# A change to a kernel

A Trainium2 kernel in raw Bass. Each change is traced through the code before it is run; then its result is given, and at the end why.

## The inputs

The reference program's inputs, by name, type and shape:

~~~text
x: float32 [8, 128, 512]
ctx_4096: float32 [8, 128, 512]
L0_attn_w_in: float32 [1284, 512]
L0_attn_conv_w: float32 [768, 4]
L0_attn_conv_b: float32 [768]
L0_attn_A_log: float32 [4]
L0_attn_D: float32 [4]
L0_attn_dt_bias: float32 [4]
L0_attn_w_out: float32 [512, 512]
L0_attn_ln1_w: float32 [512]
L0_attn_ln2_w: float32 [512]
L0_attn_gate_w: float32 [1792, 512]
L0_attn_up_w: float32 [1792, 512]
L0_attn_down_w: float32 [512, 1792]
L0_ffn_W_up: float32 [512, 512]
L0_ffn_gate_w: float32 [4, 512]
L0_ffn_expert_bias: float32 [4]
L0_ffn_lora_A: float32 [4, 8, 512]
L0_ffn_lora_B: float32 [4, 512, 8]
~~~

## The kernel

This version passes the check below. Parts that the changes do not touch are left out, as marked.

~~~python
from contextlib import ExitStack
import concourse.bass as bass
from concourse import mybir
F32 = mybir.dt.float32
F32R = mybir.dt.float32r
U8 = mybir.dt.uint8
BF16 = mybir.dt.bfloat16
ALU = mybir.AluOpType
ACT = mybir.ActivationFunctionType
AX = mybir.AxisListType
LN_EXP = "natural_log_exp_and_others"
P = 128
D = 512
DC = D // P
B = 8
L = 128
TOK = B * L
HALF = TOK // 2
HB = B // 2
H = 4
INTER = 1792
NM = INTER // P
# ... lines 23 to 26 left out
CH = 1024
# ... lines 28 to 34 left out
N_GROUP = NM
# ... lines 36 to 42 left out
WD_SET = tuple(moving for _, moving in PRODUCTS)
# ... lines 44 to 47 left out
RAW_AT = 0
SETS_AT = RAW_AT + 2 * CH
STATION_AT = SETS_AT + N_SET * 2 * CH
SIDE_AT = STATION_AT + 7 * CH
ARENA = SIDE_AT + 4 * CH
# ... lines 53 to 72 left out
def base_load(i):
    return wd_load(NM // 2) + i
def landed(n):
    return 16 * sum(raw_slot(i) == raw_slot(n) for i in range(n + 1))
def made(g, n):
    return SEQ.index((g, n)) + 1
def group_made(g):
    return max(made(g, n) for n in range(7))
def build(nc, x, ctx, ctxT, wstream, conv_w, conv_b, a_log, d_skip, dt_bias, ln1_w, ln2_w,
          gate_lora, expert_bias, lora_b, out):
    es = ExitStack()
    with es:
        def sb(name, shape, dt=F32):
            return es.enter_context(nc.sbuf_tensor(name, shape, dt))
        def sem(name):
            return es.enter_context(nc.semaphore(name))
        arena = -(-nc.sbuf_base // 32) * 32
        sb("arena", [P, 4 * ARENA], U8)
        def at(name, word, shape, dt=F32):
            return nc.alloc_sbuf_tensor_at(name, shape, dt, offset=arena + 4 * word)
        sets_t = at("sets", SETS_AT, [P, N_SET * 2 * CH], F32R)
        setsS = sets_t[:, :].rearrange("p (m s c n) -> p m s c n", m=N_SET, s=2, c=2)
        wdS = sets_t[:, :].rearrange("p (m s n) -> p m s n", m=N_SET, s=2)
        colsT = sets_t[:, B22 * 2 * CH:B22 * 2 * CH + 2 * 2 * DC * HALF] \
            .rearrange("p (b s c t) -> p b s c t", b=2, s=2, c=DC)
        sets = at("sets_f32", SETS_AT, [P, N_SET * 2 * CH])[:, :] \
            .rearrange("p (m s c n) -> p m s c n", m=N_SET, s=2, c=2)
        station_t = at("station", STATION_AT, [P, 2 * 2 * NM * P], F32R)
        groupS = station_t[:, :].rearrange("p (b s n) -> p b s n", b=2, s=2)
        hidS = groupS
        yS = station_t[:, 0:3 * CH].rearrange("p (b s n) -> p b s n", b=3, s=2)
        ringS = station_t[:, 3 * CH:7 * CH].rearrange("p (b s n) -> p b s n", b=2, s=2)
        side_t = at("side", SIDE_AT, [P, 4 * CH], F32R)
        sideS = side_t[:, :].rearrange("p (s n) -> p s n", s=2)
        side = at("side_f32", SIDE_AT, [P, 4 * CH])
        raw = at("raw", RAW_AT, [P, RAW, CH])
# ... lines 109 to 116 stand in the diff
        u2u3 = (tmp[:, 6 * D:7 * D], side[:, 4 * D:5 * D])
        u4 = (side[:, 5 * D:6 * D], side[:, 6 * D:7 * D])
        c22 = (side[:, 2 * D:3 * D], side[:, 3 * D:4 * D])
        szT = big[:, 0:4096].rearrange("p (h t) -> p h t", h=H)
        lb = big[0:3 * E * RANK, 0:D]
        cT = big[:, 4096:8192].rearrange("p (h t) -> p h t", h=H)
        xT = big[:, 8192:9216]
        bT = big[:, 9216:10240]
        dI = big[:, 10240:10752].rearrange("p (h q) -> p h q", h=H)
        dec = big[:, 10752:11776].rearrange("p (b h q) -> p b h q", b=2, h=H)
        negcs = big[0:H, 11776:12800]
        spare = big[:, 12800:13312].bitcast(BF16)
        sq_out = spare[:, 0:D]
        future = spare[:, D:2 * D].rearrange("p (h q) -> p h q", h=H)
        ln2r = big[:, 13824:14336]
        hid = big[:, :].rearrange("p (t n) -> p t n", t=B)
        hn = tmp[:, 0:1024].rearrange("p (b n) -> p b n", b=2)
        acc = tmp[:, 1024:2048].rearrange("p (b n) -> p b n", b=2)
        ln1row = acc[0:1, 0, :]
        dt_row = tmp[0:H, 2048:3072]
        sel = tmp[0:H, 3072:3584].rearrange("p (h q) -> p h q", h=H)
        u1 = tmp[:, 0:512]
        u2 = tmp[:, 512:1536].rearrange("p (b n) -> p b n", b=2)
        u3 = tmp[:, 1536:2048]
        qT = tmp[:, 2048:2560]
# ... lines 142 to 148 stand in the diff
        idle = dec[:, 0, 0:2, :].bitcast(BF16)
        xb = sb("xb", [P, 2, P + 2 * H])
        ident = sb("ident", [P, P])
        identb = sb("identb", [P, P], BF16)
        ones = sb("ones", [H, P])
        small = sb("small", [P, 23])
        epsc = small[:, 0:1]
        onec = small[:, 1:2]
        cw = sb("cw", [P, N_CONV, 4])
        cb = sb("cb", [P, N_CONV])
        dsk = small[:, 5:5 + H]
        dtb = small[0:H, 2:3]
        alog = small[0:H, 3:4]
        expa = small[0:H, 4:5]
        ga = sb("ga", [P, DC, E + E * RANK])
        zmT = sb("zmT", [3 * E * RANK, P], F32R)
        lbS = sb("lbS", [3 * E * RANK, D], F32R)
        eb = sb("eb", [P, E])
        codes = sb("codes", [P, E])
        ssq = sb("ssq", [P, 2, B])
        rst = sb("rst", [P, 2, B])
        mv = small[:, 17:23].rearrange("p (k s) -> p k s", k=3)
        lrs = small[:, 9:12]
        sm = small[:, 12:15]
        gm = small[:, 15:17]
        LN1_BANK = 7
        bank = [es.enter_context(nc.psum_tensor(f"bank{i}", [P, D], F32)) for i in range(8)]
        x_in = [sem(f"x_in{t}") for t in range(B)]
        const_in, taps_in = sem("const_in"), sem("taps_in")
        ln1_in, ln1_ps = sem("ln1_in"), sem("ln1_ps")
        raw_in = [sem(f"raw_in{i}") for i in range(RAW)]
        ctx_in = [sem(f"ctx_in{i}") for i in range(2)]
        stored = sem("stored")
        pool_setup = sem("pool_setup")
        zm_clear = sem("zm_clear")
        vec_setup = sem("vec_setup")
        idle_ok = sem("idle_ok")
        expa_ok = sem("expa_ok")
        w_hi = sem("w_hi")
        w0_hi, w0_lo, dt_lo = sem("w0_hi"), sem("w0_lo"), sem("dt_lo")
        w_lo = sem("w_lo")
        sq1, lr1, rs1, hn1 = sem("sq1"), sem("lr1"), sem("rs1"), sem("hn1")
        hT_ps, hT_hi, hT_lo = sem("hT_ps"), sem("hT_hi"), sem("hT_lo")
        ip_done, z_done = sem("ip_done"), sem("z_done")
        sp_rest, sp_sum, sp_abs, sp_relu, sp_exp, sp_ln = sem("sp_rest"), sem("sp_sum"), sem("sp_abs"), sem("sp_relu"), sem("sp_exp"), sem("sp_ln")
        dt_ok, a_ok, cs_ok = sem("dt_ok"), sem("a_ok"), sem("cs_ok")
        cv_init, cv_tap, cv_done = sem("cv_init"), sem("cv_tap"), sem("cv_done")
        s1_done, xb_ok, dec_exp = sem("s1_done"), sem("xb_ok"), sem("dec_exp")
        att_ok, attd_ok, y_ps, y_gated = sem("att_ok"), sem("attd_ok"), sem("y_ps"), sem("y_gated")
        y_hi, y_lo = sem("y_hi"), sem("y_lo")
        op_done, h_ok, hx_ok = sem("op_done"), sem("h_ok"), sem("hx_ok")
        sq2, lr2, rs2, hn2 = sem("sq2"), sem("lr2"), sem("rs2"), sem("hn2")
        h2_ps, h2_hi, h2_lo = sem("h2_ps"), sem("h2_hi"), sem("h2_lo")
        gu_done, sg_ok, hid_ok = sem("gu_done"), sem("sg_ok"), sem("hid_ok")
        h2_f32, t_lo_last = sem("h2_f32"), sem("t_lo_last")
        t_step, t_f32, t_hi, t_lo = sem("t_step"), sem("t_f32"), sem("t_hi"), sem("t_lo")
        g_sum, g_hi, g_lo = sem("g_sum"), sem("g_hi"), sem("g_lo")
        st_done, st_p1, st_u2, st_u4, st_u3 = sem("st_done"), sem("st_p1"), sem("st_u2"), sem("st_u4"), sem("st_u3")
        st_c22, st_c12, st_c21, st_c11 = sem("st_c22"), sem("st_c12"), sem("st_c21"), sem("st_c11")
        consumed = (st_p1, st_u2, st_c22, st_u3, st_c12, st_c21, st_c11)
        gate_ok, up11_ok, up_ok = sem("gate_ok"), sem("up11_ok"), sem("up_ok")
        wd_hi, wd_lo, wd_lo2 = sem("wd_hi"), sem("wd_lo"), sem("wd_lo2")
        bw_hi, bw_lo = sem("bw_hi"), sem("bw_lo")
        hid0_hi, hid0_lo = sem("hid0_hi"), sem("hid0_lo")
        lb_ok = sem("lb_ok")
        hid_hi, hid_lo, down_ps = sem("hid_hi"), sem("hid_lo"), sem("down_ps")
# ... lines 215 to 220 stand in the diff
        zmT_ps, zmT_ok, ffn_ps = sem("zmT_ps"), sem("zmT_ok"), sem("ffn_ps")
        block = es.enter_context(nc.Block())
        def tok(b):
            return bass.ts(b, L)
        def token_cols(t, part):
            return colsT[:, t // HB, part, :, bass.ts(t % HB, P)]
        def h2_sets(t):
            return slice(B12, B22 + 1) if t % 2 else slice(B11, B21 + 1)
        def h2_cols(t, part):
            return setsS[:, h2_sets(t), part, :, bass.ts(t // 2, P)]
        def h2_rows(t):
            if t < B - 2:
                first = T3 if t % 2 else T1
                return sets[:, first:first + 2, 0, :, bass.ts(2 if t < 2 else 3, P)]
            return tmp[:, bass.ds((4 + t - (B - 2)) * D, D)].rearrange("p (g c q) -> p g c q", g=2, c=2)
        def h2_bank(t):
            return 4 if t < B - 2 else t
        def h2_turned(t):
            return bank[h2_bank(t)][:, :].rearrange("p (g c q) -> p g c q", g=2, c=2)
        def classic(ab, odd, part, c):
            first = B12 if odd else B11
            return setsS[:, first + c // 2, part, c % 2, bass.ts(ab, HALF // 2)]
        def t_rows(i):
            return sets[:, T1:T4 + 1, 1, :, bass.ts(i, P)]
        def t_cols(i, part):
            return setsS[:, T1:T4 + 1, part, :, bass.ts(i, P)]
        def hid_block(m, odd):
            return hid.rearrange("p (i two) n -> p two i n", two=2)[:, odd, :, bass.ts(m, P)]
        def hid_half(m, ab):
            return hid[:, HB * ab:HB * (ab + 1), bass.ts(m, P)].rearrange("p (i two) n -> p two i n", two=2)
        def by_parity(ap):
            return ap.rearrange("p (two i n) -> p two i n", two=2, i=2)
        def product_bank(g, n):
            return bank[RING[SEQ.index((g, n)) % 8]][:, :]
        def wd(part, k):
            return wdS[:, WD_SET[k // 2], part, bass.ts(k % 2, D)]
        def half(hf):
            return bass.ts(hf, HALF)
        def blocks(ap):
# ... lines 260 to 265 stand in the diff
                sp.dma_start(raw[:, raw_slot(n), :], wstream[n]).then_inc(raw_in[raw_slot(n)], 16)
            def load_rows(t0, t1):
                for t in range(t0, t1):
                    sp.dma_start(rows[:, t, :], x[t]).then_inc(x_in[t], 16)
            load_rows(0, 1)
            sp.dma_start(ln1row, ln1_w.partition_broadcast(1)).then_inc(ln1_in, 16)
            load_rows(1, HB)
            load_chunk(0)
            load_chunk(1)
            load_rows(HB, HB + 2)
            for dst, src in ((alog[:, :], a_log), (dtb[:, :], dt_bias), (cw[:, :, :], conv_w), (cb[:, :], conv_b)):
                sp.dma_start(dst, src).then_inc(taps_in, 16)
            load_rows(HB + 2, B)
            load_chunk(2)
            for dst, src in ((dsk[:, :], d_skip.partition_broadcast(P)),
                             (ln2r, ln2_w.partition_broadcast(P)), (ga[:, :, :], gate_lora),
                             *((lb[bass.ts(i, E * RANK), :], lora_b) for i in range(3)),
                             (eb[:, :], expert_bias.partition_broadcast(P))):
                sp.dma_start(dst, src).then_inc(const_in, 16)
            load_chunk(3)
            for n in range(RAW, LOOP_CHUNK):
                sp.wait_ge(w_lo, n - RAW + 1)
                load_chunk(n)
            for g in range(G0, N_GROUP):
                n = group_load(g)
                if n < LOOP_CHUNK + 2:
                    sp.wait_ge(w_lo, n - 1)
                elif n < LOOP_CHUNK + RAW:
                    sp.wait_ge(gu_done, 4)
                    sp.wait_ge(t_f32, HB)
                else:
                    sp.wait_ge(g_sum, 4 * (g - RAW - G0 + 1))
                    sp.wait_ge(g_lo, 4 * (g - RAW - G0) + 2)
                first = LOOP_CHUNK + 3 * (g // 2 - 1) + 1
                sp.dma_start(raw[:, raw_slot(n), :].rearrange("p (a n) -> p a n", a=2),
                             wstream[first:first + 2, :, bass.ts(g % 2, D)].rearrange("a p n -> p a n")) \
# ... lines 302 to 307 left out
            for j in range(NM // 2):
# ... lines 309 to 315 left out
            for i in range(2):
                n = base_load(i)
                wait_wd_lo(sp, NM // 2 - RAW + i)
                sp.dma_start(raw[:, raw_slot(n), :], wstream[LOOP_CHUNK + 3 * (NM // 2 - 1) + 1 + i]) \
                    .then_inc(raw_in[raw_slot(n)], 16)
            for t in range(B):
                sp.wait_ge(hid_lo, t + 1)
                if t >= 2:
                    sp.wait_ge(ctx_in[t % 2], 32 * (t // 2))
                keyT, key = context(t)
                sp.dma_start(keyT, ctxT[t]).then_inc(ctx_in[t % 2], 16)
                sp.dma_start(key, ctx[t]).then_inc(ctx_in[t % 2], 16)
            sp.wait_ge(stored, 16 * B)
        @block.gpsimd
        def _(pool):
# ... lines 331 to 345 left out
            def lo_part(n, dst, hi):
                pool.wait_ge(w_hi, n + 1)
                pool.tensor_tensor(dst, raw[:, raw_slot(n), :], hi.bitcast(F32), ALU.subtract).then_inc(w_lo, 1)
            for q in range(2):
                q_ = bass.ts(q, D)
                pool.wait_ge(w0_hi, q + 1)
                pool.tensor_tensor(ringS[:, 0, 1, q_], raw[:, raw_slot(0), q_], ringS[:, 0, 0, q_].bitcast(F32),
                                   ALU.subtract).then_inc(w0_lo, 1)
# ... lines 354 to 359 left out
            for n in range(1, IN_CHUNKS):
                lo_part(n, ringS[:, n % 2, 1, :], ringS[:, n % 2, 0, :])
                if n == 2:
# ... lines 363 to 366 left out
                    pool.tensor_tensor(lbS[third, :], lb[third, :], lbS[third, :].bitcast(F32), ALU.subtract) \
# ... lines 368 to 378 left out
            def t_low(i):
                pool.wait_ge(t_hi, i + 1)
                pool.tensor_tensor(t_cols(i, 1), t_rows(i), t_cols(i, 0).bitcast(F32), ALU.subtract).then_inc(t_lo, 1)
            skip(0)
            for i in range(2):
                lo_part(OUT_CHUNK + i, sideS[:, 1, bass.ts(i, CH)], sideS[:, 0, bass.ts(i, CH)])
# ... lines 385 to 393 left out
            def weight_sums(g):
# ... lines 395 to 404 left out
                pool.tensor_tensor(s3, a11, a21, ALU.subtract).then_inc(g_sum, 1)
                pool.wait_ge(g_sum, 4 * i + 1)
                pool.tensor_tensor(s2, s1, a11, ALU.subtract).then_inc(g_sum, 1)
                pool.wait_ge(g_sum, 4 * i + 3)
                pool.tensor_tensor(s4, a12, s2, ALU.subtract).then_inc(g_sum, 1)
# ... lines 410 to 415 left out
            def wd_low(j):
                n = wd_load(j)
                pool.wait_ge(wd_hi, j + 1)
                pool.tensor_tensor(wdS[:, WD_SET[j], 1, :], raw[:, raw_slot(n), :],
                                   wdS[:, WD_SET[j], 0, :].bitcast(F32), ALU.subtract).then_inc(wd_lo2, 1)
# ... lines 421 to 444 left out
        def three_pass(pe, ps, a_hi, a_lo, b_hi, b_lo, first, last):
            pe.matmul(ps, a_hi, b_lo, start=first, stop=False)
            pe.matmul(ps, a_hi, b_hi, start=False, stop=False)
            return pe.matmul(ps, a_lo, b_hi, start=False, stop=last)
        @block.tensor
        def _(pe):
# ... lines 451 to 457 left out
            def in_proj(n, parts=1, part=0):
# ... lines 459 to 466 left out
                pe.wait_ge(hT_lo, HB * hf + (part + 1) * HB // parts)
# ... lines 468 to 477 left out
                q = bass.ts(part, width)
                for c in range(DC):
                    if m == 0:
                        for s in (1, 0):
                            mm = pe.matmul(bank[IN_BANK[n]][:, bass.ts(part, width)], w[:, 0, bass.ts(c, P)],
                                           colsT[:, hf, s, c, q], start=(c == 0 and s == 1), stop=(c == DC - 1 and s == 0))
                        continue
                    mm = three_pass(pe, bank[IN_BANK[n]][:, bass.ts(part, width)], w[:, 0, bass.ts(c, P)],
                                    w[:, 1, bass.ts(c, P)], colsT[:, hf, 0, c, q], colsT[:, hf, 1, c, q],
                                    c == 0, c == DC - 1)
                if part == parts - 1:
# ... lines 489 to 520 left out
            def out_proj(b):
# ... lines 522 to 527 left out
                for c in range(DC):
                    mm = three_pass(pe, bank[2 + b % 2][:, :],
# ... lines 530 to 540 left out
            def half_block(par, ab, g, odd):
                for c in range(DC):
                    col = g * D + c * P
                    mm = three_pass(pe, bank[4 * par + 2 * ab + g][:, bass.ts(odd, HALF // 2)],
# ... lines 545 to 553 left out
            def keep_warm(count, bk, weights, values):
                for _ in range(count):
# ... lines 556 to 606 left out
            def strassen(g, n):
# ... lines 608 to 617 left out
                for c in range(2):
                    w = bass.ds(a * HALF_K + c * P, P)
                    mm = three_pass(pe, product_bank(g, n), groupS[:, buf, 0, w], groupS[:, buf, 1, w],
# ... lines 621 to 639 left out
            def down(t, par, seg, first_use, segs=SEGS):
# ... lines 641 to 650 left out
                        pe.wait_ge(ln_u[0], t - 1)
                for k in range(k0, k1):
                    if first_tile and k % 2 == 0:
                        if k // 2 in POOL_WD:
                            pe.wait_ge(wd_lo2, POOL_WD.index(k // 2) + 1)
                        else:
                            pe.wait_ge(wd_lo, k // 2 - sum(i < k // 2 for i in POOL_WD) + 1)
                    if first_tile and k == NM - 2:
                        pe.wait_ge(hid_lo, 1)
                    mm = three_pass(pe, bank[par][:, :], hidS[:, par, 0, bass.ts(k, P)],
                                    hidS[:, par, 1, bass.ts(k, P)], wd(0, k), wd(1, k), k == 0, k == NM - 1)
                if k1 == NM:
                    mm.then_inc(down_ps, 1)
            def turn_x1(t):
                pe.wait_ge(ln_out[0], t + 1)
                for c in range(DC):
                    mm = pe.transpose(bank[2][:, bass.ts(c, P)], u1[:, bass.ts(c, P)], ident[:, :])
                mm.then_inc(q_ps, 1)
            def turn_halves(t, src, ready, banks, done):
                pe.wait_ge(ready, t + 1)
                for c in range(DC):
                    mm = pe.transpose(bank[banks[c // 2]][:, bass.ts(c % 2, P)], src[:, bass.ts(c, P)], ident[:, :])
                    if c % 2 == 1:
                        mm.then_inc(done, 1)
            def attend(t, par, halves=False):
                pe.wait_ge(q_ok, t + 1)
                pe.wait_ge(ctx_in[par], 16 * (t + 2 - par))
                keyT, _ = context(t)
                for c in range(DC):
                    if halves and c == 2:
                        pe.wait_ge(q_ok, t + 2)
                    mm = pe.matmul(bank[4][:, 0:P], qT[:, bass.ts(c, P)], blocks(keyT)[:, c, :],
                                   start=(c == 0), stop=(c == DC - 1))
                mm.then_inc(sc_ps, 1)
            def turn_ex(t):
# ... lines 686 to 694 stand in the diff
                    mm = pe.transpose(bank[3][:, bass.ts(c, P)], u2[:, par, bass.ts(c, P)], ident[:, :])
                mm.then_inc(x2_ps, 1)
            def route(t, bk=7, halves=False):
                pe.wait_ge(x2_ok, t + 2 if halves else t + 1)
                for c in range(DC):
                    mm = pe.matmul(bank[bk][:, 0:E + E * RANK], x2T[:, bass.ts(c, P)], ga[:, c, :],
                                   start=(c == 0), stop=(c == DC - 1))
                mm.then_inc(route_ps, 1)
            def base(t, first_use=False, bk=6, halves=False):
                pe.wait_ge(x2_lo, t + 1)
                if first_use:
                    pe.wait_ge(bw_lo, 2)
                elif bk == 6:
                    pe.wait_ge(ln_u[2], t)
                for c in range(DC):
                    if halves and c == 2:
                        pe.wait_ge(x2_lo, t + 2)
                    q, k = bass.ts(c, P), bass.ts(c, D)
                    three_pass(pe, bank[bk][:, :], x2S[:, 0, q], x2S[:, 1, q], sideS[:, 0, k], sideS[:, 1, k],
                               c == 0, False)
            def turn_z(t):
                pe.wait_ge(zm_ok, t + 1)
                pe.transpose(bank[7][:, P:2 * P], zm, ident[:, :]).then_inc(zmT_ps, 1)
            def lora(t, bk=6):
                pe.wait_ge(zmT_ok, t + 1)
                pe.matmul(bank[bk][:, :], zmT[:, :], lbS[:, :], start=False, stop=True).then_inc(ffn_ps, 1)
            def tail(t, par, d=True, a=True, f=True, first_d=False, first_f=False):
                if d:
                    down(t, par, 0, first_d)
                if a:
                    turn_x1(t - 1)
                if f:
                    turn_x2(t - 2, par)
                if d:
                    down(t, par, 1, first_d)
# ... lines 730 to 784 left out
        def _(act):
            def hi_part(n, dst):
                act.wait_ge(raw_in[raw_slot(n)], landed(n))
                act.activation(dst, raw[:, raw_slot(n), :], ACT.Copy).then_inc(w_hi, 1)
# ... lines 789 to 811 left out
            def hi_of_hT(t):
                act.wait_ge(hT_ps, t + 1)
                act.activation(token_cols(t, 0), blocks(bank[t % 2][:, :]), ACT.Copy).then_inc(hT_hi, 1)
            def softplus_rest(hf):
                n = IN_ORDER.index((0, hf))
                act.wait_ge(ip_done, n + 1)
                act.activation(dt_row[:, half(hf)], bank[IN_BANK[n]][DT_LO:DT_LO + H, :], ACT.Copy).then_inc(sp_rest, 1)
# ... lines 819 to 842 left out
            def decay(b):
# ... lines 844 to 846 left out
                act.activation(xb[:, b % 2, :], bank[5][:, 0:P + 2 * H], ACT.Copy).then_inc(xb_ok, 1)
# ... lines 848 to 851 left out
            def hi_of_y(b):
                act.wait_ge(y_gated, b + 1)
                act.activation(yS[:, b % 3, 0, :], hn[:, b % 2, :], ACT.Copy).then_inc(y_hi, 1)
# ... lines 855 to 858 left out
            def hi_of_h2(b):
# ... lines 860 to 864 left out
                act.activation(h2_cols(b, 0), h2_turned(b), ACT.Copy).then_inc(h2_hi, 1)
            def f32_of_h2(b):
# ... lines 867 to 869 left out
                act.activation(h2_rows(b), h2_turned(b), ACT.Copy).then_inc(h2_f32, 1)
            def hi_of_t(i):
# ... lines 872 to 874 left out
                act.activation(t_cols(i, 0), t_rows(i), ACT.Copy).then_inc(t_hi, 1)
            act.preload_act_table_set(LN_EXP)
            def first_hi(q):
                q_ = bass.ts(q, D)
                act.wait_ge(raw_in[raw_slot(0)], 16)
                act.activation(ringS[:, 0, 0, q_], raw[:, raw_slot(0), q_], ACT.Copy).then_inc(w0_hi, 1)
# ... lines 881 to 922 left out
            act.preload_act_table_set(LN_EXP)
            decay(0)
            for i in range(2):
                hi_part(OUT_CHUNK + i, sideS[:, 0, bass.ts(i, CH)])
# ... lines 927 to 932 left out
            act.preload_act_table_set(LN_EXP)
# ... lines 934 to 960 left out
            def weight_hi(g):
# ... lines 962 to 969 left out
                act.activation(groupS[:, buf, 0, 0:D], raw[:, raw_slot(n), 0:D], ACT.Copy).then_inc(g_hi, 1)
                act.activation(groupS[:, buf, 0, D:D + HALF_K], raw[:, raw_slot(n), D + HALF_K:2 * D], ACT.Copy) \
                    .then_inc(g_hi, 1)
            def sums_hi(g):
                i, buf = g - G0, g % 2
                act.wait_ge(g_sum, 4 * (i + 1))
                act.activation(groupS[:, buf, 0, D + HALF_K:7 * HALF_K], sums, ACT.Copy).then_inc(g_hi, 1)
            def copy_p1(g):
# ... lines 978 to 983 left out
                act.activation(part1[buf], product_bank(g, P1), ACT.Copy).then_inc(st_p1, 1)
# ... lines 985 to 994 left out
            def wd_high(j):
                n = wd_load(j)
                act.wait_ge(raw_in[raw_slot(n)], landed(n))
                act.wait_ge(st_done, made(LAST_UP, j))
                act.activation(wdS[:, WD_SET[j], 0, :], raw[:, raw_slot(n), :], ACT.Copy).then_inc(wd_hi, 1)
            def bw_high(i):
                n = base_load(i)
                act.wait_ge(raw_in[raw_slot(n)], landed(n))
                act.activation(sideS[:, 0, bass.ts(i, CH)], raw[:, raw_slot(n), :], ACT.Copy).then_inc(bw_hi, 1)
            sg_classic(0, 0, 0)
            weight_hi(G0)
            sg_classic(1, 1, 0)
            sums_hi(G0)
            sg_classic(2, 0, 1)
            sg_classic(3, 1, 1)
            for g in range(G0, LAST_GATE):
                weight_hi(g + 1)
                copy_p1(g)
                sums_hi(g + 1)
                if g % 2 == 0:
                    gate_silu(g, 3, st_c22, c22[0])
                    gate_silu(g, 1, st_c12, u4[0])
                    gate_silu(g, 2, st_c21, u2u3[0])
                    gate_silu(g, 0, st_c11, part1[0])
            weight_hi(LAST_UP)
            copy_p1(LAST_GATE)
            sums_hi(LAST_UP)
            copy_p1(LAST_UP)
            wd_high(0)
            gate_silu(LAST_GATE, 3, st_c22, c22[0])
            wd_high(1)
            gate_silu(LAST_GATE, 1, st_c12, u4[0])
            wd_high(2)
            gate_silu(LAST_GATE, 2, st_c21, u2u3[0])
            act.wait_ge(st_done, group_made(LAST_GATE))
            act.wait_ge(up_ok, 3 * (NM // 2 - 2))
# ... lines 1031 to 1036 stand in the diff
            act.wait_ge(up11_ok, NM // 2 - 1)
            act.activation(hidS[:, 0, 0, (NM - 2) * P:NM * P], big[:, (NM - 2) * P:NM * P], ACT.Copy).then_inc(hid_hi, 1)
            wd_high(NM // 2 - 1)
            def split_hid(t, par, first_use=False):
                if not first_use:
                    act.wait_ge(down_ps, t - 1)
                act.activation(hidS[:, par, 0, :], big[:, bass.ds(t * (NM * P), NM * P)], ACT.Copy) \
                    .then_inc(hid_hi, 1)
            def rstd(i, t, slot=None):
                k = i if slot is None else slot
                act.wait_ge(ln_mv[i], t + 1)
                act.activation(lrs[:, k:k + 1], mv[:, k, 1:2], ACT.Ln, bias=epsc[:, :]).then_inc(ln_log[i], 1)
                act.wait_ge(ln_log[i], t + 1)
                act.activation(lrs[:, k:k + 1], lrs[:, k:k + 1], ACT.Exp, scale=-0.5).then_inc(ln_rs[i], 1)
            def store(t, u=u3):
                act.wait_ge(ln_out[2], t + 1)
                act.dma_start(out[bass.ds(t, 1)].rearrange("a p n -> (a p) n"), u).then_inc(stored, 16)
            def copy_q(t):
                act.wait_ge(q_ps, t + 1)
                act.activation(qT, bank[2][:, :], ACT.Copy).then_inc(q_ok, 1)
            def copy_x2(t):
                act.wait_ge(x2_ps, t + 1)
                act.activation(x2T, bank[3][:, :], ACT.Copy).then_inc(x2_ok, 1)
            def copy_halves(t, dst, ready, banks, done):
                for i in range(2):
                    act.wait_ge(ready, t + 1 + i)
                    act.activation(dst[:, bass.ts(i, 2 * P)], bank[banks[i]][:, 0:2 * P], ACT.Copy).then_inc(done, 1)
            def exp_scores(t):
                act.wait_ge(mx_ok, t + 1)
# ... lines 1066 to 1072 stand in the diff
            def tail(t, par, a=True, f=True, g=True, split=True, first_split=False):
                if a:
                    rstd(0, t - 1)
                if g:
                    rstd(2, t - 3)
                if split:
# ... lines 1079 to 1084 stand in the diff
                    store(t - 3)
                if a:
                    exp_scores(t - 1)
                if f:
# ... lines 1089 to 1095 stand in the diff
            bw_high(1)
            tail(1, 1, f=False, g=False)
            tail(2, 0, g=False)
            with act.Fori(1, B // 2 - 1) as j:
                tail(2 * j + 1, 1)
                tail(2 * j + 2, 0)
            last = B - 1
# ... lines 1103 to 1112 stand in the diff
            copy_z(last - 2)
            exp_scores(last)
            rstd(1, last)
            copy_halves(last, x2T, x2_ps, (3, 5), x2_ok)
            copy_z(last - 1)
            rstd(2, last - 2)
            store(last - 2)
            copy_z(last)
            rstd(2, last - 1)
            rstd(2, last, slot=0)
            store(last - 1, u1)
            store(last, u_last)
        @block.vector
        def _(v):
            v.memset(epsc[:, :], EPS)
            v.memset(idle, 0.0).then_inc(idle_ok, 1)
            v.memset(ones[:, :], 1.0)
            v.memset(onec[:, :], 1.0).then_inc(vec_setup, 1)
            def norm1(t):
                v.wait_ge(rs1, t + 1)
                if t >= 2:
                    v.wait_ge(hT_ps, t - 1)
                v.scalar_tensor_tensor(out=hn[:, t % 2, :], in0=rows[:, t, :], scalar=rst[:, 0, t:t + 1],
                                       in1=bank[LN1_BANK][:, :], op0=ALU.mult, op1=ALU.mult).then_inc(hn1, 1)
            def low(t, src, hi_ready, done):
                v.wait_ge(hi_ready, t + 1)
                v.tensor_tensor(token_cols(t, 1), blocks(src), token_cols(t, 0).bitcast(F32),
                                ALU.subtract).then_inc(done, 1)
            def low1(t):
                low(t, bank[t % 2][:, :], hT_hi, hT_lo)
            v.wait_ge(ln1_ps, 1)
            norm1(0)
            norm1(1)
            norm1(2)
            low1(0)
            norm1(3)
# ... lines 1149 to 1219 left out
            def low_y(b):
                v.wait_ge(y_hi, b + 1)
                v.tensor_tensor(yS[:, b % 3, 1, :], hn[:, b % 2, :], yS[:, b % 3, 0, :].bitcast(F32), ALU.subtract) \
                    .then_inc(y_lo, 1)
            def low_h2(b):
                v.wait_ge(h2_hi, b + 1)
                v.tensor_tensor(h2_cols(b, 1), h2_turned(b), h2_cols(b, 0).bitcast(F32), ALU.subtract).then_inc(h2_lo, 1)
            def token_sums(i):
# ... lines 1228 to 1230 left out
                v.tensor_tensor(f[:, 0, :, :], b12, b11, ALU.subtract).then_inc(t_step, 1)
                v.tensor_tensor(f[:, 2, :, :], b22, b12, ALU.subtract)
                v.wait_ge(t_step, 2 * i + 1)
                v.tensor_tensor(f[:, 1, :, :], b22, f[:, 0, :, :], ALU.subtract).then_inc(t_step, 1)
                v.wait_ge(t_step, 2 * i + 2)
                v.tensor_tensor(f[:, 3, :, :], f[:, 1, :, :], b21, ALU.subtract).then_inc(t_f32, 1)
# ... lines 1237 to 1271 left out
            def weight_lo(g):
                i, n, buf = g - G0, group_load(g), g % 2
                for k, (lo, hi) in enumerate(((0, D), (D, D + HALF_K))):
                    src = raw[:, raw_slot(n), 0:D] if k == 0 else raw[:, raw_slot(n), D + HALF_K:2 * D]
                    v.wait_ge(g_hi, 3 * i + k + 1)
                    v.tensor_tensor(groupS[:, buf, 1, lo:hi], src, groupS[:, buf, 0, lo:hi].bitcast(F32), ALU.subtract) \
                        .then_inc(g_lo, 1)
            def sums_lo(g, k):
                i, buf = g - G0, g % 2
                q = bass.ds(D + HALF_K + k * D, D)
# ... lines 1282 to 1284 left out
                v.tensor_tensor(groupS[:, buf, 1, q], sums[:, bass.ts(k, D)], groupS[:, buf, 0, q].bitcast(F32),
                                ALU.subtract).then_inc(g_lo, 1)
# ... lines 1287 to 1293 left out
            def wd_low(j):
                n = wd_load(j)
                v.wait_ge(wd_hi, j + 1)
                v.tensor_tensor(wdS[:, WD_SET[j], 1, :], raw[:, raw_slot(n), :],
                                wdS[:, WD_SET[j], 0, :].bitcast(F32), ALU.subtract).then_inc(wd_lo, 1)
            def bw_low(i):
                n = base_load(i)
                v.wait_ge(bw_hi, i + 1)
                v.tensor_tensor(sideS[:, 1, bass.ts(i, CH)], raw[:, raw_slot(n), :],
                                sideS[:, 0, bass.ts(i, CH)].bitcast(F32), ALU.subtract).then_inc(bw_lo, 1)
            hidden(0, 0, 0, 0)
            v.wait_ge(t_hi, HB)
            v.tensor_tensor(t_cols(HB - 1, 1), t_rows(HB - 1), t_cols(HB - 1, 0).bitcast(F32), ALU.subtract) \
# ... lines 1307 to 1334 left out
            def make_c21(g):
                combine(g, P4, u2u3[g % 2], u2u3[g % 2], st_c21, ALU.subtract)
# ... lines 1337 to 1363 left out
            v.tensor_tensor(hidS[:, 0, 1, 0:(NM - 2) * P], big[:, 0:(NM - 2) * P],
                            hidS[:, 0, 0, 0:(NM - 2) * P].bitcast(F32), ALU.subtract).then_inc(hid0_lo, 1)
# ... lines 1366 to 1370 left out
            v.tensor_tensor(hid_block(NM - 1, 0), blocks(sg[:, 2, :]), blocks(u2u3[1]), ALU.mult)
# ... lines 1372 to 1374 left out
            v.tensor_tensor(hidS[:, 0, 1, (NM - 2) * P:NM * P], big[:, (NM - 2) * P:NM * P],
                            hidS[:, 0, 0, (NM - 2) * P:NM * P].bitcast(F32), ALU.subtract).then_inc(hid_lo, 1)
            wd_low(5)
            wd_low(6)
            def split_hid(t, par):
                v.wait_ge(hid_hi, t + 1)
                v.tensor_tensor(hidS[:, par, 1, :], big[:, bass.ds(t * (NM * P), NM * P)],
                                hidS[:, par, 0, :].bitcast(F32), ALU.subtract).then_inc(hid_lo, 1)
# ... lines 1383 to 1388 left out
            def normed(i, t, u, slot=None):
                k = i if slot is None else slot
                v.wait_ge(ln_rs[i], t + 1)
                v.tensor_scalar(u, u, mv[:, k, 0:1], lrs[:, k:k + 1], ALU.subtract, ALU.mult).then_inc(ln_out[i], 1)
            def route(t, bk=7):
# ... lines 1394 to 1402 left out
                v.wait_ge(lg_step, 5 * t + 4)
                v.tensor_scalar(lg[:, 2, :], lg[:, 1, :], gm[:, 1:2], None, ALU.is_equal).then_inc(lg_step, 1)
                v.wait_ge(lg_step, 5 * t + 5)
                er = E * RANK
                z = zm[:, 3 * er:4 * er]
                v.tensor_tensor(z.rearrange("p (e r) -> p e r", e=E),
                                bank[bk][:, E:E + er].rearrange("p (e r) -> p e r", e=E),
                                lg[:, 2, :].unsqueeze(2).broadcast_to([P, E, RANK]), ALU.mult).then_inc(z_step, 1)
                v.wait_ge(z_step, 2 * t + 1)
                v.tensor_copy(zm[:, 0:4 * er].rearrange("p (a b r) -> p a b r", a=2, b=2)[:, :, 0, :].bitcast(F32R),
                              z.unsqueeze(1).broadcast_to([P, 2, er])).then_inc(z_step, 1)
                v.wait_ge(z_step, 2 * t + 2)
                v.tensor_tensor(zm[:, er:2 * er].bitcast(F32R), z, zm[:, 0:er], ALU.subtract).then_inc(zm_ok, 1)
            def add_mlp(t, par):
                v.wait_ge(down_ps, t + 1)
                v.tensor_tensor(u1, bank[par][:, :], rows[:, bass.ds(t, 1), :].rearrange("p a n -> p (a n)"),
                                ALU.add).then_inc(ln_u[0], 1)
            def add_ffn(t, par, u=u3, bk=6, stored_tiles=None):
                v.wait_ge(ffn_ps, t + 1)
                if stored_tiles is not None:
                    v.wait_ge(stored, 16 * stored_tiles)
                v.tensor_tensor(u, bank[bk][:, :], u2[:, par, :], ALU.add).then_inc(ln_u[2], 1)
            def split_x2(t):
                v.wait_ge(x2_ok, t + 1)
                v.tensor_copy(x2S[:, 0, :], x2T).then_inc(x2_hi, 1)
                v.wait_ge(x2_hi, t + 1)
                v.tensor_tensor(x2S[:, 1, :], x2T, x2S[:, 0, :].bitcast(F32), ALU.subtract).then_inc(x2_lo, 1)
            def split_halves(t):
                for i in range(2):
                    src = x2T[:, bass.ts(i, 2 * P)]
                    v.wait_ge(x2_ok, t + 1 + i)
                    v.tensor_copy(x2S[:, 0, bass.ts(i, 2 * P)], src).then_inc(x2_hi, 1)
                    v.wait_ge(x2_hi, t + 1 + i)
                    v.tensor_tensor(x2S[:, 1, bass.ts(i, 2 * P)], src, x2S[:, 0, bass.ts(i, 2 * P)].bitcast(F32),
                                    ALU.subtract).then_inc(x2_lo, 1)
# ... lines 1438 to 1443 stand in the diff
                v.wait_ge(rinv_ok, t + 1)
                v.wait_ge(pv_ps, t + 1)
                v.scalar_tensor_tensor(out=u2[:, par, :], in0=bank[5][:, :], scalar=sm[:, 2:3], in1=u1,
                                       op0=ALU.mult, op1=ALU.add).then_inc(ln_u[1], 1)
            def tail(t, par, a=True, f=True, g=True, split=True, first_g=False):
                if a:
                    add_mlp(t - 1, 1 - par)
                    moments(0, t - 1, u1)
                if g:
                    add_ffn(t - 3, 1 - par, stored_tiles=None if first_g else t - 3)
                    moments(2, t - 3, u3)
                if a:
                    normed(0, t - 1, u1)
                if g:
                    normed(2, t - 3, u3)
                if f:
# ... lines 1460 to 1467 stand in the diff
                    add_attention(t - 1, 1 - par)
                    moments(1, t - 1, u2[:, 1 - par, :])
                    normed(1, t - 1, u2[:, 1 - par, :])
            v.wait_ge(zm_clear, 1)
            tail(0, 0, a=False, f=False, g=False)
            bw_low(0)
            bw_low(1)
            tail(1, 1, f=False, g=False)
            tail(2, 0, g=False)
            tail(3, 1, first_g=True)
            tail(4, 0)
            with v.Fori(2, B // 2 - 1) as j:
                tail(2 * j + 1, 1)
                tail(2 * j + 2, 0)
            last = B - 1
            add_mlp(last - 1, 0)
            moments(0, last - 1, u1)
            add_ffn(last - 3, 0, stored_tiles=last - 3)
            moments(2, last - 3, u3)
            normed(0, last - 1, u1)
# ... lines 1488 to 1493 stand in the diff
            add_mlp(last, 1)
            moments(0, last, u1)
# ... lines 1496 to 1502 stand in the diff
            moments(1, last, u2[:, 1, :])
            normed(1, last, u2[:, 1, :])
            route(last - 1)
            split_halves(last)
            normed(2, last - 2, u3)
            route(last, bk=1)
            add_ffn(last - 1, 0, u=u1)
            moments(2, last - 1, u1)
            add_ffn(last, 1, u=u_last, bk=0)
            moments(2, last, u_last, slot=0)
            normed(2, last - 1, u1)
            normed(2, last, u_last, slot=0)
def kernel(**inputs):
    import numpy as np
    from concourse import bacc
    from concourse.bass_utils import run_bass_kernel_spmd
    get = {k.replace("L0_", ""): np.asarray(v) for k, v in inputs.items()}
    def stationary(wT):
        return wT.reshape(DC, P, -1, P).transpose(2, 1, 0, 3).reshape(-1, P, D)
    w_inT = get["attn_w_in"].T
    inner = H * P
    dt_block = np.zeros((D, P), w_inT.dtype)
    dt_block[:, 0:H] = w_inT[:, 2 * inner + 2 * P:]
    in_blocks = stationary(np.concatenate([dt_block, w_inT[:, inner:2 * inner + 2 * P], w_inT[:, 0:inner],
                                           np.zeros((D, P), w_inT.dtype)], axis=1))
    gate, up = (stationary(get[k].T) for k in ("attn_gate_w", "attn_up_w"))
    def pairs(blocks):
        return blocks.reshape(-1, 2, P, D).transpose(0, 2, 1, 3).reshape(-1, P, CH)
    w_in = pairs(in_blocks)
    w_gu = np.concatenate([gate, up], axis=2)
    w_out, w_down, w_base = (pairs(get[k].T.reshape(-1, P, D)) for k in ("attn_w_out", "attn_down_w", "ffn_W_up"))
    ring = np.concatenate([w_gu, w_base])
    loop = [c for j in range(NM // 2) for c in (w_down[j], ring[2 * j + 2], ring[2 * j + 3])]
    wstream = np.concatenate([w_in, w_out, ring[0:2], np.stack(loop)])
    gate_lora = np.concatenate([get["ffn_gate_w"], get["ffn_lora_A"].reshape(E * RANK, D)]).T
# ... lines 1538 to 1558 left out
~~~

## The check

Each version is built for the chip and then run in the instruction-level simulator with its race detector on. The run must end, and the outputs must be finite and agree with the reference within bounds. A version can fail by a data race, a semaphore race, a deadlock, NaN or inf, wrong values, a read of memory that it has not written, or a refusal by the build. The simulator fills memory that was never written with NaN and refuses most reads of bytes that still belong to an earlier tile.

## Change 1, to the kernel above

~~~diff
--- before.py
+++ after.py
@@ -109,8 +109,13 @@
         rawS = at("rawS", RAW_AT, [P, RAW * CH], F32R)
         x2S = rawS[:, CH:2 * CH].rearrange("p (s n) -> p s n", s=2)
         rows = sb("rows", [P, B, D])
+        big_at = -(-nc.sbuf_base // 32) * 32
         big = sb("big", [P, NM * TOK])
+        keyS = nc.alloc_sbuf_tensor_at("keyS", [P, NM * TOK], F32R, offset=big_at)
+        tmp_at = -(-nc.sbuf_base // 32) * 32
         tmp = sb("tmp", [P, 7 * D])
+        exS = (nc.alloc_sbuf_tensor_at("ex_hi", [P, P], F32R, offset=tmp_at + 4 * 3200),
+               at("ex_lo", RAW_AT + 2 * CH, [P, P], F32R))
         sums = side[:, 0:CH]
         sg = tmp[:, 0:4 * D].rearrange("p (k n) -> p k n", k=4)
         part1 = (tmp[:, 4 * D:5 * D], tmp[:, 5 * D:6 * D])
@@ -142,7 +147,6 @@
         u_last = qT
         x2T = tmp[:, 2560:3072]
         ex = tmp[:, 3072:3200]
-        exT = tmp[:, 3200:3328]
         zm = tmp[:, 3328:3456]
         stats = tmp[:, 3456:3474].rearrange("p (k s) -> p k s", k=3)
         lg = tmp[:, 3488:3488 + 3 * E].rearrange("p (k e) -> p k e", k=3)
@@ -215,6 +219,7 @@
         ln_u, ln_st, ln_mv, ln_log, ln_rs, ln_out = (
             [sem(f"ln{i}_{what}") for i in (1, 2, 3)] for what in ("u", "st", "mv", "log", "rs", "out"))
         q_ps, q_ok, sc_ps, mx_ok, ex_ok = sem("q_ps"), sem("q_ok"), sem("sc_ps"), sem("mx_ok"), sem("ex_ok")
+        exT_lo, key_hi, key_lo = sem("exT_lo"), sem("key_hi"), sem("key_lo")
         rinv_ok, exT_ps, exT_ok, pv_ps = sem("rinv_ok"), sem("exT_ps"), sem("exT_ok"), sem("pv_ps")
         x2_ps, x2_ok, x2_hi, x2_lo = sem("x2_ps"), sem("x2_ok"), sem("x2_hi"), sem("x2_lo")
         route_ps, lg_step, z_step, zm_ok = sem("route_ps"), sem("lg_step"), sem("z_step"), sem("zm_ok")
@@ -260,6 +265,8 @@
             return ap.rearrange("p (c q) -> p c q", c=DC)
         def context(t):
             return (big[:, bass.ds(t * (NM * P), D)], big[:, bass.ds(t * (NM * P) + D, D)])
+        def key_part(t, part):
+            return keyS[:, bass.ds(t * (NM * P) + (1 if part else 2) * D, D)]
         @block.sync
         def _(sp):
             def load_chunk(n):
@@ -686,9 +693,10 @@
                 pe.wait_ge(ex_ok, t + 1)
                 pe.transpose(bank[4][:, P:2 * P], ex, ident[:, :]).then_inc(exT_ps, 1)
             def mix(t):
-                pe.wait_ge(exT_ok, t + 1)
-                _, key = context(t)
-                pe.matmul(bank[5][:, :], exT, key, start=True, stop=True).then_inc(pv_ps, 1)
+                pe.wait_ge(exT_lo, t + 1)
+                pe.wait_ge(key_lo, t + 1)
+                three_pass(pe, bank[5][:, :], exS[0][:, :], exS[1][:, :], key_part(t, 0), key_part(t, 1),
+                           True, True).then_inc(pv_ps, 1)
             def turn_x2(t, par):
                 pe.wait_ge(ln_out[1], t + 1)
                 for c in range(DC):
@@ -1031,6 +1039,7 @@
             act.wait_ge(up11_ok, NM // 2 - 2)
             act.activation(hidS[:, 0, 0, 0:(NM - 2) * P], big[:, 0:(NM - 2) * P], ACT.Copy).then_inc(hid0_hi, 1)
             gate_silu(LAST_GATE, 0, st_c11, part1[0])
+            act.preload_act_table_set(LN_EXP)
             wd_high(3)
             wd_high(4)
             wd_high(5)
@@ -1066,7 +1075,10 @@
                 act.activation(ex, bank[4][:, 0:P], ACT.Exp, bias=sm[:, 0:1], accum_out=sm[:, 1:2]) \
                     .then_inc(ex_ok, 1)
                 act.wait_ge(exT_ps, t + 1)
-                act.activation(exT, bank[4][:, P:2 * P], ACT.Copy).then_inc(exT_ok, 1)
+                act.activation(exS[0][:, :], bank[4][:, P:2 * P], ACT.Copy).then_inc(exT_ok, 1)
+            def key_high(t, par):
+                act.wait_ge(ctx_in[par], 16 * (t + 2 - par))
+                act.activation(key_part(t, 0), context(t)[1], ACT.Copy).then_inc(key_hi, 1)
             def copy_z(t):
                 act.wait_ge(zmT_ps, t + 1)
                 act.activation(zmT[:, :], bank[7][0:3 * E * RANK, P:2 * P], ACT.Copy).then_inc(zmT_ok, 1)
@@ -1079,6 +1091,7 @@
                     split_hid(t + 1, 1 - par, first_split)
                 if a:
                     copy_q(t - 1)
+                    key_high(t - 1, 1 - par)
                 if f:
                     copy_x2(t - 2)
                 if g:
@@ -1089,7 +1102,6 @@
                     copy_z(t - 2)
                 if a:
                     rstd(1, t - 1)
-            act.preload_act_table_set(LN_EXP)
             act.wait_ge(up_ok, 3 * (NM // 2 - 1) - 1)
             tail(0, 0, a=False, f=False, g=False, first_split=True)
             bw_high(0)
@@ -1103,10 +1115,12 @@
             rstd(0, last - 1)
             rstd(2, last - 3)
             copy_q(last - 1)
+            key_high(last - 1, 0)
             copy_x2(last - 2)
             store(last - 3)
             exp_scores(last - 1)
             rstd(1, last - 1)
+            key_high(last, 1)
             rstd(0, last)
             copy_x2(last - 1)
             copy_halves(last, qT, q_ps, (2, 0), q_ok)
@@ -1438,6 +1452,14 @@
             def row_max(t):
                 v.wait_ge(sc_ps, t + 1)
                 v.tensor_reduce(sm[:, 0:1], bank[4][:, 0:P], AX.X, ALU.max, negate=True).then_inc(mx_ok, 1)
+            def key_low(t):
+                hi, lo = key_part(t, 0), key_part(t, 1)
+                v.wait_ge(key_hi, t + 1)
+                v.tensor_tensor(lo, context(t)[1], hi.bitcast(F32), ALU.subtract).then_inc(key_lo, 1)
+            def ex_low(t):
+                v.wait_ge(exT_ok, t + 1)
+                v.tensor_tensor(exS[1][:, :], bank[4][:, P:2 * P], exS[0][:, :].bitcast(F32), ALU.subtract) \
+                    .then_inc(exT_lo, 1)
             def add_attention(t, par):
                 v.wait_ge(ex_ok, t + 1)
                 v.reciprocal(sm[:, 2:3], sm[:, 1:2]).then_inc(rinv_ok, 1)
@@ -1460,8 +1482,11 @@
                     split_x2(t - 2)
                 if a:
                     row_max(t - 1)
+                    key_low(t - 1)
                 if split:
                     split_hid(t + 1, 1 - par)
+                if a:
+                    ex_low(t - 1)
                 if f:
                     route(t - 2)
                 if a:
@@ -1488,6 +1513,8 @@
             normed(2, last - 3, u3)
             split_x2(last - 2)
             row_max(last - 1)
+            key_low(last - 1)
+            ex_low(last - 1)
             add_attention(last - 1, 0)
             moments(1, last - 1, u2[:, 0, :])
             normed(1, last - 1, u2[:, 0, :])
@@ -1496,7 +1523,9 @@
             normed(0, last, u1)
             route(last - 2)
             row_max(last)
+            key_low(last)
             split_x2(last - 1)
+            ex_low(last)
             add_ffn(last - 2, 1, stored_tiles=last - 2)
             moments(2, last - 2, u3)
             add_attention(last, 1)
~~~

### Trace

1. Hunks in order.
- Allocation: `big_at` and `keyS` give `big` an F32R name. `tmp_at` and `exS[0]` name tmp words 3200..3327. `exS[1]` is 128 words at `RAW_AT + 2 * CH`.
- `exT` is removed.
- Semaphores `exT_lo`, `key_hi`, `key_lo` are added.
- `key_part(t, part)` gives columns 1024..1535 (part 0) or 512..1023 (part 1) of tile t's 1792-word block.
- PE `mix` becomes three passes into bank 5, with waits on `exT_lo` and `key_lo`.
- ScalarE: the table preload moves before `wd_high(3)`, `exp_scores` writes `exS[0]`, and `key_high` is added in `tail` and the epilogue.
- VectorE: `key_low` and `ex_low` are added in `tail` and the epilogue.

2. Aliases. `big` is NM*TOK = 14336 words and 8 tiles of 1792 make 14336. The last `key_part(7, 0)` ends at 12544 + 1536 = 14080, inside. Each base is rounded to 32 just before its `sb` call, the same formula as `arena`. Offset 4*3200 = 12800 bytes is a multiple of 4. `exS[0]` covers the old `exT` bytes exactly. `ex` ends at 3200 and `zm` starts at 3328, so it has no new neighbour.

3. Does `key_part(t, 0)` land on live `hid`? SP issues the context only after `sp.wait_ge(hid_lo, t + 1)`, and `key_high` waits `ctx_in[par]` at `16 * (t + 2 - par)`. For t=0 that is 32, t=1 par=1 gives 32, t=2 gives 64, t=6 gives 128, t=7 par=1 gives 128. Each tile adds 32 to its parity, so the values are full counts of both DMAs. For t=0, words 1024..1535 lie under (NM-2)*P = 1536, read by the `hid0_hi` and `hid0_lo` instructions, which precede the `hid_lo` increment just as they do for the keyT bytes. Closed.

4. The low part overwrites the key itself: out and in0 are the same 512 words. They match element for element, with no shifted overlap. ScalarE has finished reading the key when `v.wait_ge(key_hi, t + 1)` passes, and that wait carries the DMA arrival too. PE's `attend` reads columns 0..511 only, and `mix` no longer takes `key` from `context`. Both VectorE inputs are SBUF tensors starting at partition 0, the same quadrant, so the Trainium skill's VectorE hang condition is not met. Closed by `key_hi`.

5. Where is `exS[1]`? It sits at word 2048, which is also `SETS_AT`. `RAW` is left out, but four chunks are issued before `for n in range(RAW, LOOP_CHUNK)`, so RAW is 4 and raw slots 2 and 3 share the first set's bytes. `h2_sets` needs B22 = B12 + 1, and `colsT` starts at B22, so set 0 looks like B12, needed only until the classic blocks end. Waits `gu_done, 4` and `t_f32, HB` guard exactly the first loop loads into slots 2 and 3.

6. Can a weight in slot 2 still be live at the first `ex_low(0)`? That is in VectorE `tail(1, 1)`. Before it come VectorE's own `wd_low` calls and `bw_low(0)`, `bw_low(1)`, whose waits on `bw_hi` cover ScalarE reads and DMA arrival. Pool's `wd_low` reads are covered because `add_mlp(0, ...)` waits `down_ps` 1, and PE `down` waited on `wd_lo2` for those chunks. The base chunks are the last loads. `x2S` is words 1024..2047, ending just before `exS[1]`. `PRODUCTS`, which gives `WD_SET`, is left out, but wd chunks staged in slots 2 and 3 could not coexist with wd results in set 0. The write finds the bytes free.

7. PE operands. `three_pass(a_hi, a_lo, b_hi, b_lo)` receives exS[0], exS[1], part 0, part 1, in that order. All are F32R written under F32R names: exS[0] by `activation`, exS[1] by `tensor_tensor`, key parts likewise. The first pass uses start True, the last stop True, and the increment rides on the last matmul. Output is 512 fp32, one bank. No other group opens inside it.

8. Bank 4. `ex_low` reads columns P:2P on VectorE. ScalarE's copy ends before `exT_ok`, so the two readers do not meet. The next PE writes there are attend(t+1) and turn_ex(t+1). `mix(t)` waits `exT_lo` and PE matmuls go in program order. VectorE `add_attention(t)` waits `pv_ps` before `add_mlp(t+1)`, which feeds `q_ok` for attend(t+1). Thus attend(t+1) follows the read by dependence also. Only one `ex_low` input is PSUM, which is legal.

9. Reuse of exS. Act writes exS[0] for t+1 after `exT_ps` t+2, from turn_ex(t+1), which needs attend(t+1) and so mix(t) finished. VectorE writes exS[1] for t+1 after that. No write-after-read hole.

10. Waits in a middle trip, t=4. VectorE: row_max(3), key_low(3), split_hid(5), ex_low(3), route(2), add_attention(3). ScalarE: split_hid(5), copy_q(3), key_high(3), copy_x2(2), store(1), exp_scores(3), copy_z(2). `key_high(3)` needs hid_lo 4, given by split_hid(3) in tail(2). split_x2(2) needs copy_x2(2), behind key_high(3), already satisfiable. `ex_low(3)` needs turn_ex(3) on PE. If PE placed turn_z(2) before turn_ex(3), route(2) would be stuck behind ex_low(3). PE's order in lines 730 onward is left out. `base(2)` needs ln_u[2] >= 2, from add_ffn(1), earlier in the same VectorE tail, so it does not block.

11. Epilogue. VectorE: key_low(6), ex_low(6), add_attention(6), which already had to wait for mix(6). Then route(5), row_max(7), key_low(7), split_x2(6), ex_low(7), add_ffn(5). ScalarE `key_high(7)` comes after rstd(1, 6) and needs ctx_in[1] at 128, fed by hid_lo 8 from split_hid(7) in tail(6). ScalarE exp_scores(7) follows copy_z(5), fed by route(5), done. One coupling remains: `base(6)` with bank 6 waits ln_u[2] >= 6, i.e. add_ffn(5), now behind ex_low(7), which needs turn_ex(7). A cycle forms only if PE issues base(6) before turn_ex(7). Those lines are left out, and no printed line shows that order.

12. Counts. key_hi, key_lo and exT_lo each have one producer, one increment per tile: t = 0, then 1, Fori middle 2..5, then 6 and 7, eight in all. Tail(1) to tail(6) give t-1 = 0..5, and the epilogue gives 6 and 7. Same for `key_high`. The Fori pairs 3..6 match on both engines.

13. Table preload. It now follows the last `gate_silu(LAST_GATE, 0, ...)`. Between it and `tail` the printed lines run only Copy, which the Trainium skill's ScalarE page says every set contains. Ln and Exp come later under LN_EXP. Closed.

14. Weighing. Memory, operand and count checks close. The riskiest new access is VectorE's write of `exS[1]` into raw slot 2, closed by `bw_low(1)` in front and the `down_ps` wait. The remaining risk is a hang through unseen PE order around turn_ex, turn_z and base(6), possible but not shown. The forecast is a pass.

Verdict before the run: it passes the check (chance of passing: 75 in 100).

### Result

The version passed the check.

## Why change 1 passed

A near version deadlocked:

~~~text
DeadlockException: Deadlock detected!
simulate(): machine quiescent with 47 timeline(s) still parked — deadlock:
  core 0 I-2502: parked on SemWait { wait: SyncWait { sync_type: semaphore, id: 220, ant_name: Some("ln2_out"), wait_mode: sem_ge_imm, wait_value: Some(7), wait_reg: None }, receive_overhead_ns: 29 }
  core 0 I-3319: parked on SemWait { wait: SyncWait { sync_type: semaphore, id: 211, ant_name: Some("ln2_mv"), wait_mode: sem_ge_imm, wait_value: Some(7), wait_reg: None }, receive_overhead_ns: 8 }
[cut]
~~~

From that version to this one:

~~~diff
--- before.py
+++ after.py
@@ -1517,5 +1517,4 @@
             ex_low(last - 1)
             add_attention(last - 1, 0)
-            key_low(last)
             moments(1, last - 1, u2[:, 0, :])
             normed(1, last - 1, u2[:, 0, :])
@@ -1525,4 +1524,5 @@
             route(last - 2)
             row_max(last)
+            key_low(last)
             split_x2(last - 1)
             ex_low(last)
~~~

The most fragile place is the epilogue position of `key_low(last)` on VectorE. With `last` = 7 it waits for `key_hi` to reach 8, which comes from `key_high(last, 1)` on ScalarE. ScalarE issues that after `rstd(1, last - 1)`, whose `act.wait_ge(ln_mv[i], t + 1)` needs 7 from VectorE's `moments(1, last - 1, u2[:, 0, :])`.

Here VectorE runs `moments` and `normed` for tile 6 first. `normed` gets its `ln_rs` from `rstd(1, 6)`, ScalarE goes on to `key_high(7)`, and the later `key_low(last)` can be met.

The near version put `key_low(last)` before `moments`. VectorE then waited for `key_hi` 8, while ScalarE waited for tile 6's moments, queued behind that wait. The message shows I-3319 parked on `ln2_mv` at 7, matching `rstd(1, 6)`, and I-2502 on `ln2_out` at 7, likely PE's `turn_x2` of tile 6, waiting for the missing `normed`. VectorE's own wait is in the cut part, so its `key_hi` 8 is inferred from the code.

The deciding rule comes from the code: each engine meets its waits in program order, so a wait must not stand ahead of work its producer needs.

On a chip. No chip run of this version is shown, and a pass in the simulator leaves that open.

The trace in hindsight. The forecast was right, but the deciding order was never closed. Step 11 noted that `key_high(7)` "comes after rstd(1, 6)", yet it left `moments(1, 6)` out of the VectorE list and did not test it against `key_low(7)`; step 14 ranked `exS[1]` riskiest instead.

Step 12 is false in "The Fori pairs 3..6 match on both engines": VectorE's `v.Fori(2, B // 2 - 1)` runs only tails 5 and 6, with 3 and 4 written out; the total of eight stands.

Steps 5 and 6 rested on left-out `RAW`, `B12` and `PRODUCTS`; steps 10 and 11 on left-out PE order. The pass shows no deadlock from that order and no wrong values from `exS[1]` in the simulator.

To carry over. When a change adds a cross-engine handoff in an unrolled epilogue, list what the producer's engine waits for before it produces, and check that the consumer's engine issues those increments ahead of its new wait.
